# A change to a kernel

A Trainium2 kernel in raw Bass. Each change is traced through the code before it is run; then its result is given, and at the end why.

## The inputs

The reference program's inputs, by name, type and shape:

~~~text
x: float32 [4, 512, 128]
ctx_1024: float32 [4, 77, 128]
L0_ffn_gate_w: float32 [128, 8]
L0_ffn_bias: float32 [8]
L0_ffn_up_w: float32 [8, 128, 512]
L0_ffn_up_b: float32 [8, 512]
L0_ffn_down_w: float32 [8, 512, 128]
L0_ffn_down_b: float32 [8, 128]
L0_ffn_sw_up: float32 [128, 512]
L0_ffn_sb_up: float32 [512]
L0_ffn_sw_down: float32 [512, 128]
L0_ffn_sb_down: float32 [128]
~~~

## The kernel

This version passes the check below. Parts that the changes do not touch are left out, as marked.

~~~python
from contextlib import ExitStack
import concourse.bass as bass
from concourse import mybir
F32 = mybir.dt.float32
F16 = mybir.dt.float16
U32 = mybir.dt.uint32
ALU = mybir.AluOpType
ACT = mybir.ActivationFunctionType
AX_X = mybir.AxisListType.X
P = 128
B, S, H = 4, 512, 128
SMALL = 77
TILES = B * S // P
TPB = S // P
BLOCKS = 16
W = S // BLOCKS
STEPS = SMALL + BLOCKS - 1
LANES = B * BLOCKS
DIST_BOUNDS = 0, 8, 24, 48, STEPS
MASK_BOUNDS = 0, 24, 48, 66, 76, 84
MASK_STEPS = max(b - a for a, b in zip(MASK_BOUNDS, MASK_BOUNDS[1:]))
PATH_BOUNDS = STEPS, 64, 36, 8, 0
PAIRS = 2 * (W + 1)
PAD = BLOCKS - 1
PITCH = B * S
DRAM_ROWS = SMALL + 2 * PAD + (B - 1) * BLOCKS
BIG = 1e30
EPS = 1e-5
E, TOP = 8, 2
I = 4 * H
NCH = I // P
SLOTS = 2
HALVES = 2
ET = 2 * P
PARTS = ET // P
TILES_EACH = B * S // ET
EXPERT_TILES = -(-((TOP * B * S + E * (ET - 1)) // ET) // SLOTS) * SLOTS
ROUNDS = EXPERT_TILES // SLOTS
WSCALE = 256.0
OUT_SCALE = 0.1
def build(nc, x, ctx_in, gate_w, gate_b, up_w, up_b, down_w, down_b, sw_up, sb_up, sw_down, sb_down, out):
    with ExitStack() as stack:
        def sb(name, shape, dt=F32):
            return stack.enter_context(nc.sbuf_tensor(name, shape, dt))
        def sem(name):
            return stack.enter_context(nc.semaphore(name))
        banks = [stack.enter_context(nc.psum_tensor(f"bank{i}", [P, 512], F32)) for i in range(8)]
        arena_a = sb("arena_a", [P, STEPS * (W + 1)])
        arena_b = sb("arena_b", [P, (STEPS + 1) * (W + 1)])
        arena_c = sb("arena_c", [P, STEPS * (W + 1)])
# ... lines 51 to 55 left out
        arena_g = sb("arena_g", [P, (STEPS + 1) * PAIRS])
# ... lines 57 to 65 left out
        x_sb = sb("x_sb", [P, TILES, H])
# ... lines 67 to 69 left out
        eps = sb("eps", [P, 1])
        stats = sb("stats", [P, TILES, 6])
        mv = sb("mv", [P, TILES, 2])
        sd = sb("sd", [P, TILES])
        rstd = sb("rstd", [P, TILES])
        row_and_place = sb("row_and_place", [P, TILES, H + 1])
        y = row_and_place[:, :, 0:H]
        yT = arena_f[:, 0:B * S].rearrange("p (b s) -> p b s", s=S)
        ysqT = arena_f[:, B * S:2 * B * S].rearrange("p (b s) -> p b s", s=S)
# ... lines 79 to 83 left out
        x2 = sb("x2", [P, TILES, H])
# ... lines 85 to 103 left out
        top = sb("top", [P, TOP, TILES])
# ... lines 105 to 107 left out
        pick = sb("pick", [P, TOP, TILES, E])
        picked = sb("picked", [P, TILES, E], F16)
        denom = sb("denom", [P, TILES])
        weight = sb("weight", [P, TOP, TILES])
        part = sb("part", [P, TOP, TILES, E])
        gates = sb("gates", [P, TILES, E + 1])
        before = sb("before", [P, P], F16)
# ... lines 115 to 132 left out
        yT_hi = arena_a[:, 0:TILES * P // 2].bitcast(F16)
        yT_lo = arena_a[:, TILES * P // 2:TILES * P].bitcast(F16)
        by_token = arena_b[:, 0:TILES * H], arena_c[:, 0:TILES * H]
        acc = arena_d[:, 0:TILES * H]
        gatesT = ysqT[0:E + 1, :, :].rearrange("e b s -> e (b s)")
        def within(arena, start, shape, dt=F32):
            n = 1
            for m in shape:
                n *= m
            n = n // 2 if dt == F16 else n
            view = arena[:, start:start + n]
            view = view.bitcast(F16) if dt == F16 else view
            names = " ".join("abc"[:len(shape)])
            sizes = dict(zip("abc", shape))
            return view.rearrange(f"p ({names}) -> p {names}", **sizes), start + n
        x_flat = x_sb[:].rearrange("p n d -> p (n d)")
        total, at = within(x_flat, 0, (2, TPB, H))
        result, at = within(x_flat, at, (2, TPB, H))
        hid, at = within(arena_f, 0, (SLOTS, HALVES, I * PARTS // HALVES))
        hid_hi, at = within(arena_d, TILES * H, (SLOTS, HALVES, I * PARTS // HALVES), F16)
        shared_hi, at = within(arena_d, at, (2, NCH, S), F16)
        y_row, at = within(arena_d, at, (SLOTS, PARTS, H))
        xT_hi, at = within(arena_d, at, (SLOTS, ET), F16)
        xT_lo, at = within(arena_a, TILES * P, (SLOTS, ET), F16)
        hid_lo, at = within(arena_g, 0, (SLOTS, HALVES, I * PARTS // HALVES), F16)
        shared_g, at = within(arena_g, at, (2, S))
        shared_lo, at = within(arena_g, at, (2, NCH, S), F16)
        x_row, at = within(arena_g, at, (SLOTS, PARTS, H + 1))
        row_and_place2, at = within(arena_c, 0, (TILES, H + 1))
        zeros = sb("zeros", [P, H])
        pad_place = sb("pad_place", [P, EXPERT_TILES * PARTS])
        result_place = sb("result_place", [P, EXPERT_TILES * PARTS], U32)
        peak = sb("peak", [P, B, TPB])
        peak_eps = sb("peak_eps", [P, B, TPB])
        inv_peak = sb("inv_peak", [P, B, TPB])
        dist_dram = nc.dram_tensor("dist_dram", (DRAM_ROWS, PITCH), F32, kind="Internal")
        path_dram = nc.dram_tensor("path_dram", (DRAM_ROWS, PITCH), F32, kind="Internal")
        sorted_dram = nc.dram_tensor("sorted_dram", (EXPERT_TILES * ET, H + 1), F32, kind="Internal")
        expert_dram = nc.dram_tensor("expert_dram", (TOP * B * S + EXPERT_TILES * ET, H), F32, kind="Internal")
        x_in = [sem(f"x_in{b}") for b in range(B)]
        ctx_ld = sem("ctx_ld")
# ... lines 174 to 208 left out
        added_in_psum = sem("added_in_psum")
        x2_ready = sem("x2_ready")
# ... lines 211 to 218 left out
        stats2_ready = sem("stats2_ready")
        var2_ready = sem("var2_ready")
        sd2_ready = sem("sd2_ready")
        rstd2_ready = sem("rstd2_ready")
        y2_ready = sem("y2_ready")
        y2T_in_psum = sem("y2T_in_psum")
        y2T_hi_ready = sem("y2T_hi_ready")
        y2T_lo_ready = sem("y2T_lo_ready")
# ... lines 227 to 237 left out
        zeroed = sem("zeroed")
        scattered = sem("scattered")
        second_rows = sem("second_rows")
        place_kept = sem("place_kept")
# ... lines 242 to 244 left out
        xT_ready = sem("xT_ready")
        up_done = sem("up_done")
        gelu_done = sem("gelu_done")
# ... lines 248 to 250 left out
        y_row_ready = sem("y_row_ready")
# ... lines 252 to 256 left out
        s_down_done = sem("s_down_done")
        acc_ready = sem("acc_ready")
        by_token_in = [sem(f"by_token_in{b}") for b in range(B)]
        total_step = sem("total_step")
        tail = sem("tail")
        result_ready = sem("result_ready")
        out_done = [sem(f"out_done{i}") for i in range(2)]
        x_tiles = x.rearrange("b (n p) d -> b p n d", p=P)
        out_tiles = out.rearrange("b (n p) d -> b p n d", p=P)
        UP_BANK, XT_BANK, Y_BANK, S_UP_BANK, S_DOWN_BANK = 0, 4, 5, 6, 7
        S_UP_BANKS = 6, 3
        def batch_tiles(b):
            return slice(b * TPB, (b + 1) * TPB)
        def skewed(dram, s0, s1):
            return bass.AP(tensor=dram, offset=(PAD + s0 - (BLOCKS - 1)) * PITCH + B * S - W,
                           ap=[[PITCH - W, LANES], [PITCH, s1 - s0], [1, W]])
        def matrix_rows(dram, r0, r1, b0=0, b1=B):
            return bass.AP(tensor=dram, offset=(PAD + r0 + BLOCKS * b0) * PITCH + (B - 1 - b0) * S,
                           ap=[[PITCH, r1 - r0], [BLOCKS * PITCH - S, b1 - b0], [1, S]])
        def mask_views(s0, s1):
            odd, even = slice(2 * W + 1, 1, -2), slice(2 * W, 0, -2)
            return goes_on[:, s0:s1, odd], leaves[:, s0:s1, even], leaves[:, s0:s1, odd]
        block = stack.enter_context(nc.Block())
        @block.sync
        def _(sp):
            for b in range(B):
                sp.dma_start(x_sb[:, batch_tiles(b), :], x_tiles[b]).then_inc(x_in[b], 16)
            sp.wait_ge(big_ready, 1)
            for r0 in (-PAD, SMALL):
# ... lines 286 to 300 left out
            sp.dma_start(down_b_all[E:E + 1, :], sb_down.rearrange("(a d) -> a d", a=1)).then_inc(small_ld, 16)
            sp.wait_ge(ffn_const_ready, 1)
            pads = sorted_dram.ap().rearrange("(j p) d -> p j d", p=P)
            with nc.allow_non_contiguous_dma(reason="one number a row, while the warping runs"):
                sp.dma_start(pads[:, :, H:H + 1], pad_place[:].unsqueeze(2)).then_inc(zeroed, 16)
            sp.dma_start(pads[:, :, 0:H], zeros[:].unsqueeze(1).to_broadcast([P, EXPERT_TILES * PARTS, H])).then_inc(zeroed, 16)
            for e in range(E + 1):
                for m in range(2):
# ... lines 309 to 311 left out
                    if m == 0:
                        sp.dma_start(stage[:, 0, :], up_w[e] if e < E else sw_up).then_inc(stage_ld[0], 16)
                    else:
                        src = down_w[e] if e < E else sw_down
# ... lines 316 to 323 left out
            def load(j, k):
                rows = sorted_dram.ap()[bass.ds(j * ET, ET), :].rearrange("(n p) d -> p n d", p=P)
                sp.dma_start(x_row[:, k], rows).then_inc(x_row_in[k], 16)
            sp.wait_ge(scattered, 16 * TOP * TILES)
            for k in range(SLOTS):
                load(k, k)
# ... lines 330 to 348 left out
        def _(pool):
# ... lines 350 to 353 left out
            pool.affine_select(out=ident[:], in_=ident[:], compare_op=ALU.not_equal, fill=1.0, base=0,
                               pattern=[[-1, P]], channel_multiplier=1).then_inc(const_ready, 1)
            pool.memset(big[:], BIG).then_inc(big_ready, 1)
            pool.memset(best[:, :, 0], BIG)
# ... lines 358 to 360 left out
            for e in range(2):
                last = pool.affine_select(out=ends[:, e, :], in_=ends[:, e, :], compare_op=ALU.not_equal, fill=1.0,
                                          base=(e - 1) * (BLOCKS - 1), pattern=[[-BLOCKS, B]], channel_multiplier=1)
            last.then_inc(pads_ready, 1)
            pool.memset(goes_on[:, :, 2::2], 1.0)
            pool.memset(path[:, STEPS, :], 0.0)
# ... lines 367 to 376 left out
                      allow_small_or_imprecise_dtypes=True)
            pool.iota(row_and_place[:, :, H], pattern=[[P, TILES]], base=0, channel_multiplier=1,
                      allow_small_or_imprecise_dtypes=True)
            pool.iota(pad_place[:], pattern=[[P, EXPERT_TILES * PARTS]], base=TOP * B * S, channel_multiplier=1,
                      allow_small_or_imprecise_dtypes=True)
            pool.iota(tile_no[:], pattern=[[1, EXPERT_TILES]], base=0, channel_multiplier=0,
                      allow_small_or_imprecise_dtypes=True).then_inc(pool_step, 1)
            pool.wait_ge(pool_step, 3)
            pool.memset(carry_on[:, :, 0], 0.0)
            pool.affine_select(out=before[:], in_=before[:], compare_op=ALU.is_ge, fill=0.0, base=-1,
                               pattern=[[1, P]], channel_multiplier=-1).then_inc(ffn_const_ready, 1)
            pool.wait_ge(compared, 1)
            pool.memset(leaves[:, :, 0], 0.0)
            pool.memset(leaves[:, STEPS - 1, 1:2], 0.0).then_inc(marks_ready, 1)
            for k, (s0, s1) in enumerate(zip(MASK_BOUNDS, MASK_BOUNDS[1:])):
# ... lines 392 to 395 left out
                pool.wait_ge(compared, s1)
                pool.tensor_scalar(not_left, went_left, -1.0, 1.0, ALU.mult, ALU.add).then_inc(mask_ready, 1)
                pool.wait_ge(mask_ready, 3 * k + 1)
                pool.tensor_tensor(went_up, is_up[:, s0:s1], not_left, ALU.mult).then_inc(mask_ready, 1)
                pool.wait_ge(mask_ready, 3 * k + 2)
                pool.tensor_tensor(went_diag, not_left, went_up, ALU.subtract).then_inc(mask_ready, 1)
            pool.wait_ge(small_hi, 1)
            pool.tensor_tensor(gate_lo[:], gate_ld[:], gate_hi[:], ALU.subtract).then_inc(weights_ready, 1)
            for e in range(E + 1):
                cols = slice(e * I, (e + 1) * I)
                for m, (hi, lo) in enumerate(((up_hi, up_lo), (down_hi, down_lo))):
                    pool.wait_ge(halves_hi, 2 * e + m + 1)
                    pool.tensor_tensor(lo[:, cols], stage[:, m, :], hi[:, cols], ALU.subtract).then_inc(halves_lo, 1)
            pool.wait_ge(path_out, 16 * (len(PATH_BOUNDS) - 1))
            pool.iota(row_and_place2[:, :, H], pattern=[[P, TILES]], base=B * S, channel_multiplier=1,
                      allow_small_or_imprecise_dtypes=True).then_inc(second_rows, 1)
            for b in range(B):
                pool.wait_ge(y2_ready, b + 1)
                pool.tensor_copy(row_and_place2[:, batch_tiles(b), 0:H], y[:, batch_tiles(b), :]
                                 ).then_inc(second_rows, 1)
            pool.wait_ge(zeroed, 16 * 2)
            pool.wait_ge(slots_ready, 1)
            for k, src in enumerate((row_and_place, row_and_place2)):
# ... lines 419 to 424 left out
                    ).then_inc(scattered, 16)
            def keep_place(j):
                pool.wait_ge(x_row_in[j % SLOTS], 16 * (j // SLOTS + 1))
                pool.tensor_copy(result_place[:, j * PARTS:(j + 1) * PARTS], x_row[:, j % SLOTS, :, H]
                                 ).then_inc(place_kept, 1)
            ahead = 2 * SLOTS
            for j in range(ahead):
                keep_place(j)
            for j in range(EXPERT_TILES):
                if j + ahead < EXPERT_TILES:
                    keep_place(j + ahead)
                pool.wait_ge(place_kept, j + 1)
                pool.wait_ge(y_row_ready, j + 1)
                for n in range(PARTS):
                    place_of = result_place[:, j * PARTS + n:j * PARTS + n + 1]
                    pool.indirect_dma_start(
                        out=expert_dram.ap(), in_=y_row[:, j % SLOTS, n, :], in_offset=None,
                        out_offset=bass.IndirectOffsetOnAxis(ap=place_of, axis=0)
                    ).then_inc(y_row_out[j % SLOTS], 16)
        @block.scalar
        def _(act):
            act.dma_start(ctx_sb[:], ctx_in.rearrange("b i d -> i b d")).then_inc(ctx_ld, 16)
            act.wait_ge(ctx_ld, 16)
# ... lines 448 to 453 left out
            for b in range(B):
                t = batch_tiles(b)
                act.wait_ge(var_ready, b + 1)
                act.activation(sd[:, t], mv[:, t, 1], ACT.Sqrt, bias=eps[:]).then_inc(sd_ready, 1)
            for b in range(B):
                act.wait_ge(yT_in_psum, b + 1)
                act.activation(yT[:, b, :], banks[b][:], ACT.Copy).then_inc(yT_ready, 1)
                act.activation(ysqT[:, b, :], banks[b][:], ACT.Square).then_inc(yT_ready, 1)
            for b in range(B):
                act.wait_ge(d2_ready, b + 1)
                act.activation(dist[:, b, :], dist[:, b, :], ACT.Sqrt).then_inc(dist_ready, 1)
            act.wait_ge(small_ld, 16 * 6)
            act.mul(gate_ld[:], gate_ld[:], WSCALE).then_inc(scaled_ready, 1)
            act.wait_ge(biasT_in_psum, 1)
            act.activation(up_bias[:].rearrange("p e c -> p (e c)"), banks[0][:, 0:(E + 1) * NCH], ACT.Copy
                           ).then_inc(up_bias_ready, 1)
            act.wait_ge(scaled_ready, 1)
            act.activation(gate_hi[:], gate_ld[:], ACT.Copy).then_inc(small_hi, 1)
            for e in range(E + 1):
                cols = slice(e * I, (e + 1) * I)
                for m, hi in enumerate((up_hi, down_hi)):
                    n = 2 * e + m
                    act.wait_ge(stage_ld[m], 16 * (e + 1))
                    act.mul(stage[:, m, :], stage[:, m, :], WSCALE).then_inc(scaled_ready, 1)
                    act.wait_ge(scaled_ready, n + 2)
                    act.activation(hi[:, cols], stage[:, m, :], ACT.Copy).then_inc(halves_hi, 1)
            for s1, s0 in zip(PATH_BOUNDS, PATH_BOUNDS[1:]):
                act.wait_ge(path_ready, STEPS - s0)
                act.activation(path_cells[:, s0:s1, :], path[:, s0:s1, 2 * W:0:-2], ACT.Copy).then_inc(cells_ready, 1)
            for b in range(B):
                t = batch_tiles(b)
                act.wait_ge(var2_ready, b + 1)
                act.activation(sd[:, t], mv[:, t, 1], ACT.Sqrt, bias=eps[:]).then_inc(sd2_ready, 1)
            for b in range(B):
                act.wait_ge(y2T_in_psum, b + 1)
                act.activation(yT_hi[:, b * S:(b + 1) * S], banks[4 + b][:], ACT.Copy).then_inc(y2T_hi_ready, 1)
            act.wait_ge(logits_ready, 1)
            act.activation(score[:], logits[:], ACT.Sigmoid).then_inc(score_ready, 1)
            act.wait_ge(gatesT_in_psum, 1)
            for b in range(B):
                act.activation(gatesT[:, b * S:(b + 1) * S], banks[b][0:E + 1, :], ACT.Copy).then_inc(gatesT_ready, 1)
            def shared():
                for n in range(B * NCH):
                    act.wait_ge(s_up_done, n + 1)
                    if n >= 2:
                        act.wait_ge(s_hid_ready, n - 1)
                    act.activation(shared_g[:, n % 2, :], banks[S_UP_BANKS[n % 2]][:], ACT.Gelu,
                                   bias=up_bias[:, E, n % NCH:n % NCH + 1], scale=1.0 / WSCALE).then_inc(s_gelu_done, 1)
            def x_high(j, k):
                act.wait_ge(xT_in_psum, j + 1)
                act.activation(xT_hi[:, k, :], banks[XT_BANK][:, 0:ET], ACT.Copy).then_inc(xT_hi_ready, 1)
            def gelu(j, k, first=False):
                for m in range(HALVES):
                    act.wait_ge(up_done, j * HALVES + (m + 1))
                    if not first:
                        act.wait_ge(hid_ready, j * HALVES + (m + 1 - SLOTS * HALVES))
                    for q in range(NCH // HALVES):
                        cols = slice(q * ET, (q + 1) * ET)
                        bias = tile_bias[:, bass.ds(j, 1), m * (NCH // HALVES) + q]
                        last = act.activation(hid[:, k, m, cols], banks[UP_BANK + HALVES * k + m][:, cols], ACT.Gelu,
                                              bias=bias, scale=1.0 / WSCALE)
                    last.then_inc(gelu_done, 1)
            def y_copy(j, k, i, first=False):
                act.wait_ge(y_done, j + 1)
                if not first:
                    act.wait_ge(y_row_out[k], i * (16 * PARTS))
                act.activation(y_row[:, k].rearrange("p n d -> p (n d)"), banks[Y_BANK][:, 0:PARTS * H], ACT.Copy
                               ).then_inc(y_row_ready, 1)
            shared()
            for k in range(SLOTS):
                x_high(k, k)
# ... lines 525 to 539 left out
                j = EXPERT_TILES - SLOTS + k
                y_copy(j - SLOTS, k, ROUNDS - 2)
                gelu(j, k)
            for k in range(SLOTS):
                y_copy(EXPERT_TILES - SLOTS + k, k, ROUNDS - 1)
        @block.tensor
        def _(pe):
            pe.wait_ge(const_ready, 1)
            pe.wait_ge(ctx_ld, 16)
            for b in range(B):
                mm = pe.transpose(banks[7][:, b * SMALL:(b + 1) * SMALL], ctx_sb[:, b, :], ident[0:SMALL, 0:SMALL])
            mm.then_inc(ctxT_in_psum, 1)
            for b in range(B):
                for n in range(TPB):
                    pe.wait_ge(y_ready, b * TPB + n + 1)
                    mm = pe.transpose(banks[b][:, n * P:(n + 1) * P], y[:, b * TPB + n, :], ident[:])
                mm.then_inc(yT_in_psum, 1)
            pe.wait_ge(ctxT_ready, 1)
            for b in range(B):
# ... lines 559 to 597 left out
            def three_passes(o, a_hi, a_lo, b_hi, b_lo, start, stop):
                pe.matmul(o, a_hi, b_hi, start=start, stop=False)
                pe.matmul(o, a_hi, b_lo, start=False, stop=False)
                return pe.matmul(o, a_lo, b_hi, start=False, stop=stop)
            def shared_up(b, c):
                n = b * NCH + c
                if n == 1:
                    pe.wait_ge(gatesT_ready, B)
                if n >= 2:
                    pe.wait_ge(s_gelu_done, n - 1)
                w = slice(E * I + c * P, E * I + (c + 1) * P)
                t = slice(b * S, (b + 1) * S)
                three_passes(banks[S_UP_BANKS[n % 2]][:], up_hi[:, w], up_lo[:, w], yT_hi[:, t], yT_lo[:, t],
                             True, True).then_inc(s_up_done, 1)
            def shared_down(b, n):
                if n == 0:
                    pe.wait_ge(s_hid_ready, (b + 1) * NCH)
                    if b:
                        pe.wait_ge(acc_ready, b)
                o = banks[S_DOWN_BANK][:, n * H:(n + 1) * H]
                t = b * TPB + n
# ... lines 619 to 624 left out
                if n == TPB - 1:
                    mm.then_inc(s_down_done, 1)
            def shared():
                for b in range(B + 1):
                    for n in range(NCH):
                        if b < B:
                            shared_up(b, n)
                        if b:
                            shared_down(b - 1, n)
            expert_reg = [pe.alloc_register(f"expert{k}") for k in range(SLOTS)]
            def turn(j, k, r, first=False):
                pe.wait_ge(x_row_in[k], (r + 1) * 16)
                if not first:
                    pe.wait_ge(xT_ready, j)
                for n in range(PARTS):
                    mm = pe.transpose(banks[XT_BANK][:, n * P:(n + 1) * P], x_row[:, k, n, 0:H], ident[:])
                mm.then_inc(xT_in_psum, 1)
            def up(j, k, first=False):
                pe.reg_load(expert_reg[k], tile_expert[0:1, bass.ds(j, 1)])
                e = pe.snap(expert_reg[k], min_val=0, max_val=E - 1)
                pe.wait_ge(xT_ready, j + 1)
                for m in range(HALVES):
                    if not first:
                        pe.wait_ge(gelu_done, j * HALVES + (m + 1 - SLOTS * HALVES))
                    for q in range(NCH // HALVES):
                        c = m * (NCH // HALVES) + q
                        o = banks[UP_BANK + HALVES * k + m][:, q * ET:(q + 1) * ET]
                        w = bass.ds(e * I + c * P, P)
                        mm = three_passes(o, up_hi[:, w], up_lo[:, w], xT_hi[:, k, :], xT_lo[:, k, :], True, True)
                    mm.then_inc(up_done, 1)
            def down(j, k, first=False):
                e = pe.snap(expert_reg[k], min_val=0, max_val=E - 1)
                pe.wait_ge(hid_ready, j * HALVES + HALVES)
                if not first:
                    pe.wait_ge(y_row_ready, j)
                for n in range(PARTS):
                    for c in range(NCH):
                        w = bass.ds(e * I + c * P, P)
                        m, q = c // (NCH // HALVES), c % (NCH // HALVES)
                        h = slice(q * ET + n * P, q * ET + (n + 1) * P)
                        mm = three_passes(banks[Y_BANK][:, n * H:(n + 1) * H], hid_hi[:, k, m, h], hid_lo[:, k, m, h],
                                          down_hi[:, w], down_lo[:, w], c == 0, c == NCH - 1)
                mm.then_inc(y_done, 1)
            shared()
            pe.wait_ge(table_ready, 1)
            for k in range(SLOTS):
                turn(k, k, 0, first=(k == 0))
            for k in range(SLOTS):
                up(k, k, first=True)
                turn(SLOTS + k, k, 1)
            for k in range(SLOTS):
                down(k, k, first=(k == 0))
                up(SLOTS + k, k)
                turn(2 * SLOTS + k, k, 2)
            with pe.Fori(2, ROUNDS - 1) as i:
# ... lines 680 to 683 left out
                    turn(j + SLOTS, k, i + 1)
            for k in range(SLOTS):
                down(EXPERT_TILES - 2 * SLOTS + k, k)
                up(EXPERT_TILES - SLOTS + k, k)
            for k in range(SLOTS):
                down(EXPERT_TILES - SLOTS + k, k)
        @block.vector
        def _(dve):
            def norm_stats(src, b, stats_sem, var_sem):
                for n in range(b * TPB, (b + 1) * TPB):
                    ins = dve.bn_stats(stats[:, n, :], src[:, n, :])
                ins.then_inc(stats_sem, 1)
                dve.wait_ge(stats_sem, b + 1)
                for n in range(b * TPB, (b + 1) * TPB):
                    ins = dve.bn_aggr(mv[:, n, :], stats[:, n, :])
                ins.then_inc(var_sem, 1)
            def norm_apply(src, b, sd_sem, rstd_sem, y_sem):
                t = batch_tiles(b)
                dve.wait_ge(sd_sem, b + 1)
                dve.reciprocal(rstd[:, t], sd[:, t]).then_inc(rstd_sem, 1)
                dve.wait_ge(rstd_sem, b + 1)
                for n in range(b * TPB, (b + 1) * TPB):
                    ins = dve.tensor_scalar(y[:, n, :], src[:, n, :], mv[:, n, 0:1], rstd[:, n:n + 1],
                                            ALU.subtract, ALU.mult)
                    if y_sem is y_ready:
                        ins.then_inc(y_sem, 1)
                if y_sem is not y_ready:
                    ins.then_inc(y_sem, 1)
# ... lines 712 to 763 left out
            for n, s in enumerate(reversed(range(STEPS))):
# ... lines 765 to 773 left out
                dve.wait_ge(back_inputs_ready, 2 * (n + 1))
                dve.tensor_tensor_scan(path[:, s, 0:PAIRS - 1], goes_on[:, s, 0:PAIRS - 1], inflow[:, 0:PAIRS - 1],
                                       edge[:, s % 2:s % 2 + 1], ALU.mult, ALU.max).then_inc(path_ready, 1)
            for b in range(B):
                t = batch_tiles(b)
                dve.wait_ge(added_in_psum, b + 1)
                dve.tensor_tensor(x2[:, t, :].rearrange("p n d -> p (n d)"), banks[b][:],
                                  x_sb[:, t, :].rearrange("p n d -> p (n d)"), ALU.add).then_inc(x2_ready, 1)
                dve.wait_ge(x2_ready, b + 1)
                norm_stats(x2, b, stats2_ready, var2_ready)
            for b in range(B):
                norm_apply(x2, b, sd2_ready, rstd2_ready, y2_ready)
            for b in range(B):
                dve.wait_ge(y2T_hi_ready, b + 1)
                dve.tensor_tensor(yT_lo[:, b * S:(b + 1) * S], banks[4 + b][:], yT_hi[:, b * S:(b + 1) * S],
                                  ALU.subtract).then_inc(y2T_lo_ready, 1)
            def per_tile(v):
                return v.unsqueeze(2).to_broadcast([P, TILES, E])
            def per_expert(v):
                return v.unsqueeze(1).to_broadcast([P, TILES, E])
            def each_tile(v, n=TILES):
                return v.unsqueeze(2).to_broadcast([P, E, n])
            steps = [0]
            def routed(ins):
                steps[0] += 1
                ins.then_inc(route, 1)
                dve.wait_ge(route, steps[0])
            dve.wait_ge(logits_in_psum, 1)
            dve.scalar_tensor_tensor(logits[:], banks[0][:, 0:TILES * E].rearrange("p (n e) -> p n e", e=E),
                                     1.0 / WSCALE, per_expert(gate_b_sb[:]), ALU.mult, ALU.add).then_inc(logits_ready, 1)
            dve.wait_ge(score_ready, 1)
            for k, sc in enumerate((score, score2)):
# ... lines 806 to 810 left out
                if k == 0:
                    routed(dve.scalar_tensor_tensor(score2[:], pick[:, 0], -4.0, score[:], ALU.mult, ALU.add))
            dve.tensor_tensor(picked[:], pick[:, 0], pick[:, 1], ALU.add).then_inc(picked_ready, 1)
            routed(dve.scalar_tensor_tensor(denom[:], top[:, 0, :], 1e-6, top[:, 1, :], ALU.add, ALU.add))
            routed(dve.reciprocal(denom[:], denom[:]))
            for k in range(TOP):
                routed(dve.tensor_tensor(weight[:, k, :], top[:, k, :], denom[:], ALU.mult))
            dve.wait_ge(ranks_in_psum, 1)
            routed(dve.tensor_copy(in_tile[:], banks[5][:, 0:P].rearrange("p (n e) -> p e n", e=E)))
            routed(dve.tensor_tensor_scan(running[:].rearrange("p e n -> p (e n)"),
# ... lines 821 to 833 left out
            routed(dve.tensor_reduce(slot_f[:], part[:], AX_X, ALU.add))
            dve.tensor_copy(slot[:], slot_f[:].rearrange("p k n -> p (k n)")).then_inc(slots_ready, 1)
            for k in range(TOP):
                routed(dve.scalar_tensor_tensor(part[:, k], pick[:, k], WSCALE, per_tile(weight[:, k, :]),
                                                ALU.mult, ALU.mult))
            dve.tensor_tensor(gates[:, :, 0:E], part[:, 0], part[:, 1], ALU.add).then_inc(gates_ready, 1)
            def every_tile(v):
                return v.unsqueeze(1).to_broadcast([P, EXPERT_TILES, E])
# ... lines 842 to 853 left out
            def shared():
                for b in range(B + 1):
                    for c in range(NCH if b < B else 0):
                        n = b * NCH + c
                        dve.wait_ge(s_gelu_done, n + 1)
                        if b >= 2:
                            dve.wait_ge(s_down_done, b - 1)
                        dve.tensor_copy(shared_hi[:, b % 2, c, :], shared_g[:, n % 2, :]).then_inc(s_hi_ready, 1)
                        dve.wait_ge(s_hi_ready, n + 1)
                        dve.tensor_tensor(shared_lo[:, b % 2, c, :], shared_g[:, n % 2, :], shared_hi[:, b % 2, c, :],
                                          ALU.subtract).then_inc(s_hid_ready, 1)
                    if b:
                        done = b - 1
                        dve.wait_ge(s_down_done, done + 1)
                        dve.tensor_copy(acc[:, done * S:(done + 1) * S], banks[S_DOWN_BANK][:]).then_inc(acc_ready, 1)
            def x_low(j, k):
                dve.wait_ge(xT_hi_ready, j + 1)
                dve.tensor_tensor(xT_lo[:, k, :], banks[XT_BANK][:, 0:ET], xT_hi[:, k, :], ALU.subtract
                                  ).then_inc(xT_ready, 1)
            def hidden_halves(j, k, first=False):
                for m in range(HALVES):
                    dve.wait_ge(gelu_done, j * HALVES + (m + 1))
                    if m == 0 and not first:
                        dve.wait_ge(y_done, j - 1)
                    dve.tensor_copy(hid_hi[:, k, m, :], hid[:, k, m, :]).then_inc(hid_hi_ready, 1)
                    dve.wait_ge(hid_hi_ready, j * HALVES + (m + 1))
                    dve.tensor_tensor(hid_lo[:, k, m, :], hid[:, k, m, :], hid_hi[:, k, m, :], ALU.subtract
                                      ).then_inc(hid_ready, 1)
# ... lines 882 to 891 left out
            for k in range(SLOTS):
                hidden_halves(EXPERT_TILES - SLOTS + k, k)
            for b in range(B):
                tot, tsteps = total[:, b % 2], b * TOP * TPB
                dve.wait_ge(acc_ready, b + 1)
                dve.wait_ge(by_token_in[b], 16 * TOP)
                for k in range(TOP):
                    if k:
                        dve.wait_ge(total_step, tsteps + k * TPB)
                    for n in range(TPB):
                        t = b * TPB + n
                        prev = tot[:, n, :] if k else acc[:, t * H:(t + 1) * H]
                        dve.scalar_tensor_tensor(tot[:, n, :], by_token[k][:, t * H:(t + 1) * H],
                                                 weight[:, k, t:t + 1], prev, ALU.mult, ALU.add).then_inc(total_step, 1)
                dve.wait_ge(total_step, tsteps + TOP * TPB)
                dve.tensor_reduce(peak[:, b, :], tot, AX_X, ALU.max, apply_absolute_value=True).then_inc(tail, 1)
                dve.wait_ge(tail, 4 * b + 1)
                dve.tensor_scalar(peak_eps[:, b, :], peak[:, b, :], OUT_SCALE / WSCALE, 1e-6, ALU.mult, ALU.add
                                  ).then_inc(tail, 1)
                dve.wait_ge(tail, 4 * b + 2)
                dve.reciprocal(peak[:, b, :], peak_eps[:, b, :]).then_inc(tail, 1)
                dve.wait_ge(tail, 4 * b + 3)
                dve.tensor_scalar(inv_peak[:, b, :], peak[:, b, :], OUT_SCALE / WSCALE, None, ALU.mult
                                  ).then_inc(tail, 1)
                dve.wait_ge(tail, 4 * b + 4)
                if b >= 2:
                    dve.wait_ge(out_done[b % 2], 16 * (b // 2))
                for n in range(TPB):
# ... lines 920 to 922 left out
_INS = ["x", "ctx_1024"] + ["L0_ffn_" + n for n in ("gate_w", "bias", "up_w", "up_b", "down_w", "down_b",
                                                   "sw_up", "sb_up", "sw_down", "sb_down")]
def kernel(**inputs):
# ... lines 926 to 930 left out
    for name in _INS:
        a = np.ascontiguousarray(inputs[name])
        arrays[f"in_{name}"] = a
        args.append(nc.dram_tensor(f"in_{name}", a.shape, mybir.dt.from_np(a.dtype), kind="ExternalInput").ap())
    args.append(nc.dram_tensor("out_0", (B, S, H), F32, kind="ExternalOutput").ap())
# ... lines 936 to 939 left out
~~~

## The check

Each version is built for the chip and then run in the instruction-level simulator with its race detector on. The run must end, and the outputs must be finite and agree with the reference within bounds. A version can fail by a data race, a semaphore race, a deadlock, NaN or inf, wrong values, a read of memory that it has not written, or a refusal by the build. The simulator fills memory that was never written with NaN and refuses most reads of bytes that still belong to an earlier tile.

## Change 1, to the kernel above

~~~diff
--- before.py
+++ after.py
@@ -72,7 +72,8 @@
         mv = sb("mv", [P, TILES, 2])
         sd = sb("sd", [P, TILES])
         rstd = sb("rstd", [P, TILES])
-        row_and_place = sb("row_and_place", [P, TILES, H + 1])
+        shift = sb("shift", [P, TILES])
+        row_and_place = sb("row_and_place", [P, TILES, H + 2])
         y = row_and_place[:, :, 0:H]
         yT = arena_f[:, 0:B * S].rearrange("p (b s) -> p b s", s=S)
         ysqT = arena_f[:, B * S:2 * B * S].rearrange("p (b s) -> p b s", s=S)
@@ -108,7 +109,6 @@
         pick = sb("pick", [P, TOP, TILES, E])
         picked = sb("picked", [P, TILES, E], F16)
         denom = sb("denom", [P, TILES])
-        weight = sb("weight", [P, TOP, TILES])
         part = sb("part", [P, TOP, TILES, E])
         gates = sb("gates", [P, TILES, E + 1])
         before = sb("before", [P, P], F16)
@@ -157,17 +157,19 @@
         hid_lo, at = within(arena_g, 0, (SLOTS, HALVES, I * PARTS // HALVES), F16)
         shared_g, at = within(arena_g, at, (2, S))
         shared_lo, at = within(arena_g, at, (2, NCH, S), F16)
-        x_row, at = within(arena_g, at, (SLOTS, PARTS, H + 1))
-        row_and_place2, at = within(arena_c, 0, (TILES, H + 1))
+        x_row, at = within(arena_g, at, (SLOTS, PARTS, H + 2))
+        row_and_place2, at = within(arena_c, 0, (TILES, H + 2))
+        weight = row_and_place[:, :, H + 1], row_and_place2[:, :, H + 1]
         zeros = sb("zeros", [P, H])
-        pad_place = sb("pad_place", [P, EXPERT_TILES * PARTS])
+        pad_place = sb("pad_place", [P, EXPERT_TILES * PARTS, 2])
+        result_weight = sb("result_weight", [P, EXPERT_TILES * PARTS])
         result_place = sb("result_place", [P, EXPERT_TILES * PARTS], U32)
         peak = sb("peak", [P, B, TPB])
         peak_eps = sb("peak_eps", [P, B, TPB])
         inv_peak = sb("inv_peak", [P, B, TPB])
         dist_dram = nc.dram_tensor("dist_dram", (DRAM_ROWS, PITCH), F32, kind="Internal")
         path_dram = nc.dram_tensor("path_dram", (DRAM_ROWS, PITCH), F32, kind="Internal")
-        sorted_dram = nc.dram_tensor("sorted_dram", (EXPERT_TILES * ET, H + 1), F32, kind="Internal")
+        sorted_dram = nc.dram_tensor("sorted_dram", (EXPERT_TILES * ET, H + 2), F32, kind="Internal")
         expert_dram = nc.dram_tensor("expert_dram", (TOP * B * S + EXPERT_TILES * ET, H), F32, kind="Internal")
         x_in = [sem(f"x_in{b}") for b in range(B)]
         ctx_ld = sem("ctx_ld")
@@ -220,6 +222,7 @@
         var2_ready = sem("var2_ready")
         sd2_ready = sem("sd2_ready")
         rstd2_ready = sem("rstd2_ready")
+        shift_ready = sem("shift_ready")
         y2_ready = sem("y2_ready")
         y2T_in_psum = sem("y2T_in_psum")
         y2T_hi_ready = sem("y2T_hi_ready")
@@ -257,14 +260,15 @@
         s_down_done = sem("s_down_done")
         acc_ready = sem("acc_ready")
         by_token_in = [sem(f"by_token_in{b}") for b in range(B)]
-        total_step = sem("total_step")
+        pair_ready = sem("pair_ready")
         tail = sem("tail")
         result_ready = sem("result_ready")
         out_done = [sem(f"out_done{i}") for i in range(2)]
         x_tiles = x.rearrange("b (n p) d -> b p n d", p=P)
         out_tiles = out.rearrange("b (n p) d -> b p n d", p=P)
-        UP_BANK, XT_BANK, Y_BANK, S_UP_BANK, S_DOWN_BANK = 0, 4, 5, 6, 7
+        UP_BANK, XT_BANK, S_DOWN_BANK = 0, 4, 7
         S_UP_BANKS = 6, 3
+        Y_BANKS = 5, 6
         def batch_tiles(b):
             return slice(b * TPB, (b + 1) * TPB)
         def skewed(dram, s0, s1):
@@ -301,8 +305,8 @@
             sp.dma_start(down_b_all[E:E + 1, :], sb_down.rearrange("(a d) -> a d", a=1)).then_inc(small_ld, 16)
             sp.wait_ge(ffn_const_ready, 1)
             pads = sorted_dram.ap().rearrange("(j p) d -> p j d", p=P)
-            with nc.allow_non_contiguous_dma(reason="one number a row, while the warping runs"):
-                sp.dma_start(pads[:, :, H:H + 1], pad_place[:].unsqueeze(2)).then_inc(zeroed, 16)
+            with nc.allow_non_contiguous_dma(reason="two numbers a row, while the warping runs"):
+                sp.dma_start(pads[:, :, H:H + 2], pad_place[:]).then_inc(zeroed, 16)
             sp.dma_start(pads[:, :, 0:H], zeros[:].unsqueeze(1).to_broadcast([P, EXPERT_TILES * PARTS, H])).then_inc(zeroed, 16)
             for e in range(E + 1):
                 for m in range(2):
@@ -377,7 +381,8 @@
                       allow_small_or_imprecise_dtypes=True)
             pool.iota(row_and_place[:, :, H], pattern=[[P, TILES]], base=0, channel_multiplier=1,
                       allow_small_or_imprecise_dtypes=True)
-            pool.iota(pad_place[:], pattern=[[P, EXPERT_TILES * PARTS]], base=TOP * B * S, channel_multiplier=1,
+            pool.memset(pad_place[:, :, 1], 0.0)
+            pool.iota(pad_place[:, :, 0], pattern=[[P, EXPERT_TILES * PARTS]], base=TOP * B * S, channel_multiplier=1,
                       allow_small_or_imprecise_dtypes=True)
             pool.iota(tile_no[:], pattern=[[1, EXPERT_TILES]], base=0, channel_multiplier=0,
                       allow_small_or_imprecise_dtypes=True).then_inc(pool_step, 1)
@@ -425,6 +430,7 @@
                     ).then_inc(scattered, 16)
             def keep_place(j):
                 pool.wait_ge(x_row_in[j % SLOTS], 16 * (j // SLOTS + 1))
+                pool.tensor_copy(result_weight[:, j * PARTS:(j + 1) * PARTS], x_row[:, j % SLOTS, :, H + 1])
                 pool.tensor_copy(result_place[:, j * PARTS:(j + 1) * PARTS], x_row[:, j % SLOTS, :, H]
                                  ).then_inc(place_kept, 1)
             ahead = 2 * SLOTS
@@ -441,6 +447,11 @@
                         out=expert_dram.ap(), in_=y_row[:, j % SLOTS, n, :], in_offset=None,
                         out_offset=bass.IndirectOffsetOnAxis(ap=place_of, axis=0)
                     ).then_inc(y_row_out[j % SLOTS], 16)
+            for b in range(B):
+                cols = slice(b * S, (b + 1) * S)
+                pool.wait_ge(by_token_in[b], 16 * TOP)
+                pool.tensor_tensor(by_token[0][:, cols], by_token[0][:, cols], by_token[1][:, cols], ALU.add
+                                   ).then_inc(pair_ready, 1)
         @block.scalar
         def _(act):
             act.dma_start(ctx_sb[:], ctx_in.rearrange("b i d -> i b d")).then_inc(ctx_ld, 16)
@@ -480,13 +491,21 @@
             for s1, s0 in zip(PATH_BOUNDS, PATH_BOUNDS[1:]):
                 act.wait_ge(path_ready, STEPS - s0)
                 act.activation(path_cells[:, s0:s1, :], path[:, s0:s1, 2 * W:0:-2], ACT.Copy).then_inc(cells_ready, 1)
-            for b in range(B):
-                t = batch_tiles(b)
-                act.wait_ge(var2_ready, b + 1)
-                act.activation(sd[:, t], mv[:, t, 1], ACT.Sqrt, bias=eps[:]).then_inc(sd2_ready, 1)
-            for b in range(B):
-                act.wait_ge(y2T_in_psum, b + 1)
-                act.activation(yT_hi[:, b * S:(b + 1) * S], banks[4 + b][:], ACT.Copy).then_inc(y2T_hi_ready, 1)
+            for b in range(B + 2):
+                if b < B:
+                    t = batch_tiles(b)
+                    act.wait_ge(var2_ready, b + 1)
+                    act.activation(sd[:, t], mv[:, t, 1], ACT.Sqrt, bias=eps[:]).then_inc(sd2_ready, 1)
+                if 0 < b <= B:
+                    act.wait_ge(shift_ready, b)
+                    for t in range((b - 1) * TPB, b * TPB):
+                        last = act.activation(y[:, t, :], x2[:, t, :], ACT.Identity, bias=shift[:, t:t + 1],
+                                              scale=rstd[:, t:t + 1])
+                    last.then_inc(y2_ready, 1)
+                if b > 1:
+                    act.wait_ge(y2T_in_psum, b - 1)
+                    act.activation(yT_hi[:, (b - 2) * S:(b - 1) * S], banks[4 + b - 2][:], ACT.Copy
+                                   ).then_inc(y2T_hi_ready, 1)
             act.wait_ge(logits_ready, 1)
             act.activation(score[:], logits[:], ACT.Sigmoid).then_inc(score_ready, 1)
             act.wait_ge(gatesT_in_psum, 1)
@@ -517,8 +536,10 @@
                 act.wait_ge(y_done, j + 1)
                 if not first:
                     act.wait_ge(y_row_out[k], i * (16 * PARTS))
-                act.activation(y_row[:, k].rearrange("p n d -> p (n d)"), banks[Y_BANK][:, 0:PARTS * H], ACT.Copy
-                               ).then_inc(y_row_ready, 1)
+                for n in range(PARTS):
+                    last = act.activation(y_row[:, k, n], banks[Y_BANKS[k]][:, n * H:(n + 1) * H], ACT.Copy,
+                                          scale=result_weight[:, bass.ds(j * PARTS + n, 1)])
+                last.then_inc(y_row_ready, 1)
             shared()
             for k in range(SLOTS):
                 x_high(k, k)
@@ -540,6 +561,7 @@
                 j = EXPERT_TILES - SLOTS + k
                 y_copy(j - SLOTS, k, ROUNDS - 2)
                 gelu(j, k)
+            act.wait_ge(place_kept, EXPERT_TILES)
             for k in range(SLOTS):
                 y_copy(EXPERT_TILES - SLOTS + k, k, ROUNDS - 1)
         @block.tensor
@@ -639,30 +661,25 @@
                 for n in range(PARTS):
                     mm = pe.transpose(banks[XT_BANK][:, n * P:(n + 1) * P], x_row[:, k, n, 0:H], ident[:])
                 mm.then_inc(xT_in_psum, 1)
-            def up(j, k, first=False):
+            def up(j, k):
                 pe.reg_load(expert_reg[k], tile_expert[0:1, bass.ds(j, 1)])
                 e = pe.snap(expert_reg[k], min_val=0, max_val=E - 1)
-                pe.wait_ge(xT_ready, j + 1)
                 for m in range(HALVES):
-                    if not first:
-                        pe.wait_ge(gelu_done, j * HALVES + (m + 1 - SLOTS * HALVES))
                     for q in range(NCH // HALVES):
                         c = m * (NCH // HALVES) + q
                         o = banks[UP_BANK + HALVES * k + m][:, q * ET:(q + 1) * ET]
                         w = bass.ds(e * I + c * P, P)
                         mm = three_passes(o, up_hi[:, w], up_lo[:, w], xT_hi[:, k, :], xT_lo[:, k, :], True, True)
                     mm.then_inc(up_done, 1)
-            def down(j, k, first=False):
+            def down(j, k):
                 e = pe.snap(expert_reg[k], min_val=0, max_val=E - 1)
                 pe.wait_ge(hid_ready, j * HALVES + HALVES)
-                if not first:
-                    pe.wait_ge(y_row_ready, j)
                 for n in range(PARTS):
                     for c in range(NCH):
                         w = bass.ds(e * I + c * P, P)
                         m, q = c // (NCH // HALVES), c % (NCH // HALVES)
                         h = slice(q * ET + n * P, q * ET + (n + 1) * P)
-                        mm = three_passes(banks[Y_BANK][:, n * H:(n + 1) * H], hid_hi[:, k, m, h], hid_lo[:, k, m, h],
+                        mm = three_passes(banks[Y_BANKS[k]][:, n * H:(n + 1) * H], hid_hi[:, k, m, h], hid_lo[:, k, m, h],
                                           down_hi[:, w], down_lo[:, w], c == 0, c == NCH - 1)
                 mm.then_inc(y_done, 1)
             shared()
@@ -670,10 +687,10 @@
             for k in range(SLOTS):
                 turn(k, k, 0, first=(k == 0))
             for k in range(SLOTS):
-                up(k, k, first=True)
+                up(k, k)
                 turn(SLOTS + k, k, 1)
             for k in range(SLOTS):
-                down(k, k, first=(k == 0))
+                down(k, k)
                 up(SLOTS + k, k)
                 turn(2 * SLOTS + k, k, 2)
             with pe.Fori(2, ROUNDS - 1) as i:
@@ -684,6 +701,8 @@
                     turn(j + SLOTS, k, i + 1)
             for k in range(SLOTS):
                 down(EXPERT_TILES - 2 * SLOTS + k, k)
+                if k == SLOTS - 1:
+                    pe.wait_ge(xT_ready, EXPERT_TILES)
                 up(EXPERT_TILES - SLOTS + k, k)
             for k in range(SLOTS):
                 down(EXPERT_TILES - SLOTS + k, k)
@@ -774,15 +793,21 @@
                 dve.wait_ge(back_inputs_ready, 2 * (n + 1))
                 dve.tensor_tensor_scan(path[:, s, 0:PAIRS - 1], goes_on[:, s, 0:PAIRS - 1], inflow[:, 0:PAIRS - 1],
                                        edge[:, s % 2:s % 2 + 1], ALU.mult, ALU.max).then_inc(path_ready, 1)
-            for b in range(B):
-                t = batch_tiles(b)
-                dve.wait_ge(added_in_psum, b + 1)
-                dve.tensor_tensor(x2[:, t, :].rearrange("p n d -> p (n d)"), banks[b][:],
-                                  x_sb[:, t, :].rearrange("p n d -> p (n d)"), ALU.add).then_inc(x2_ready, 1)
-                dve.wait_ge(x2_ready, b + 1)
-                norm_stats(x2, b, stats2_ready, var2_ready)
-            for b in range(B):
-                norm_apply(x2, b, sd2_ready, rstd2_ready, y2_ready)
+            for b in range(B + 1):
+                if b < B:
+                    t = batch_tiles(b)
+                    dve.wait_ge(added_in_psum, b + 1)
+                    dve.tensor_tensor(x2[:, t, :].rearrange("p n d -> p (n d)"), banks[b][:],
+                                      x_sb[:, t, :].rearrange("p n d -> p (n d)"), ALU.add).then_inc(x2_ready, 1)
+                    dve.wait_ge(x2_ready, b + 1)
+                    norm_stats(x2, b, stats2_ready, var2_ready)
+                if b:
+                    t = batch_tiles(b - 1)
+                    dve.wait_ge(sd2_ready, b)
+                    dve.reciprocal(rstd[:, t], sd[:, t]).then_inc(rstd2_ready, 1)
+                    dve.wait_ge(rstd2_ready, b)
+                    dve.scalar_tensor_tensor(shift[:, t], mv[:, t, 0], -1.0, rstd[:, t], ALU.mult, ALU.mult
+                                             ).then_inc(shift_ready, 1)
             for b in range(B):
                 dve.wait_ge(y2T_hi_ready, b + 1)
                 dve.tensor_tensor(yT_lo[:, b * S:(b + 1) * S], banks[4 + b][:], yT_hi[:, b * S:(b + 1) * S],
@@ -814,7 +839,7 @@
             routed(dve.scalar_tensor_tensor(denom[:], top[:, 0, :], 1e-6, top[:, 1, :], ALU.add, ALU.add))
             routed(dve.reciprocal(denom[:], denom[:]))
             for k in range(TOP):
-                routed(dve.tensor_tensor(weight[:, k, :], top[:, k, :], denom[:], ALU.mult))
+                routed(dve.tensor_tensor(weight[k], top[:, k, :], denom[:], ALU.mult))
             dve.wait_ge(ranks_in_psum, 1)
             routed(dve.tensor_copy(in_tile[:], banks[5][:, 0:P].rearrange("p (n e) -> p e n", e=E)))
             routed(dve.tensor_tensor_scan(running[:].rearrange("p e n -> p (e n)"),
@@ -834,7 +859,7 @@
             routed(dve.tensor_reduce(slot_f[:], part[:], AX_X, ALU.add))
             dve.tensor_copy(slot[:], slot_f[:].rearrange("p k n -> p (k n)")).then_inc(slots_ready, 1)
             for k in range(TOP):
-                routed(dve.scalar_tensor_tensor(part[:, k], pick[:, k], WSCALE, per_tile(weight[:, k, :]),
+                routed(dve.scalar_tensor_tensor(part[:, k], pick[:, k], WSCALE, per_tile(weight[k]),
                                                 ALU.mult, ALU.mult))
             dve.tensor_tensor(gates[:, :, 0:E], part[:, 0], part[:, 1], ALU.add).then_inc(gates_ready, 1)
             def every_tile(v):
@@ -892,28 +917,22 @@
             for k in range(SLOTS):
                 hidden_halves(EXPERT_TILES - SLOTS + k, k)
             for b in range(B):
-                tot, tsteps = total[:, b % 2], b * TOP * TPB
-                dve.wait_ge(acc_ready, b + 1)
-                dve.wait_ge(by_token_in[b], 16 * TOP)
-                for k in range(TOP):
-                    if k:
-                        dve.wait_ge(total_step, tsteps + k * TPB)
-                    for n in range(TPB):
-                        t = b * TPB + n
-                        prev = tot[:, n, :] if k else acc[:, t * H:(t + 1) * H]
-                        dve.scalar_tensor_tensor(tot[:, n, :], by_token[k][:, t * H:(t + 1) * H],
-                                                 weight[:, k, t:t + 1], prev, ALU.mult, ALU.add).then_inc(total_step, 1)
-                dve.wait_ge(total_step, tsteps + TOP * TPB)
+                tot = total[:, b % 2]
+                flat = tot.rearrange("p n d -> p (n d)")
+                dve.wait_ge(pair_ready, b + 1)
+                dve.tensor_tensor(flat, by_token[0][:, b * S:(b + 1) * S], acc[:, b * S:(b + 1) * S], ALU.add
+                                  ).then_inc(tail, 1)
+                dve.wait_ge(tail, 5 * b + 1)
                 dve.tensor_reduce(peak[:, b, :], tot, AX_X, ALU.max, apply_absolute_value=True).then_inc(tail, 1)
-                dve.wait_ge(tail, 4 * b + 1)
+                dve.wait_ge(tail, 5 * b + 2)
                 dve.tensor_scalar(peak_eps[:, b, :], peak[:, b, :], OUT_SCALE / WSCALE, 1e-6, ALU.mult, ALU.add
                                   ).then_inc(tail, 1)
-                dve.wait_ge(tail, 4 * b + 2)
+                dve.wait_ge(tail, 5 * b + 3)
                 dve.reciprocal(peak[:, b, :], peak_eps[:, b, :]).then_inc(tail, 1)
-                dve.wait_ge(tail, 4 * b + 3)
+                dve.wait_ge(tail, 5 * b + 4)
                 dve.tensor_scalar(inv_peak[:, b, :], peak[:, b, :], OUT_SCALE / WSCALE, None, ALU.mult
                                   ).then_inc(tail, 1)
-                dve.wait_ge(tail, 4 * b + 4)
+                dve.wait_ge(tail, 5 * b + 5)
                 if b >= 2:
                     dve.wait_ge(out_done[b % 2], 16 * (b // 2))
                 for n in range(TPB):
~~~

### Trace

1. Inventory.
   - Buffers: `shift` is new; `row_and_place`, `row_and_place2`, `x_row` and `sorted_dram` widen to H+2; `weight` becomes column H+1 of the two row buffers; `pad_place` gains an axis; `result_weight` is new.
   - Semaphores and names: `shift_ready` is new, `total_step` becomes `pair_ready`, `Y_BANK` becomes `Y_BANKS = 5, 6`, and `S_UP_BANK` goes.
   - SP writes two columns per pad row. Pool adds a memset, a weight copy in `keep_place`, and a final pair add.
   - ACT merges the sd loop with the y and yT_hi work. `y_copy` scales by `result_weight`, and one `place_kept` wait is added.
   - PE loses the `xT_ready` and `gelu_done` waits in `up` and the `y_row_ready` wait in `down`, and gains one `xT_ready` wait.
   - DVE pipelines the second norm, and the tail counts five per batch.

2. Shapes. EXPERT_TILES = 6136 // 256 = 23, rounded up to a multiple of `SLOTS`, 24, so there are 48 pad columns. `pads[:, :, H:H+2]` is [128,48,2], and `pad_place[:]` matches. `arena_c` holds 92·33 = 3036 words, and `row_and_place2` needs 16·130 = 2080. In `arena_g` (93·66 = 6138), `hid_lo` ends at 1024, `shared_g` at 2048, `shared_lo` at 4096 and `x_row` at 4616. All fit. Net SBUF growth is a few hundred bytes.

3. Pad bytes. `pool.memset(pad_place[:, :, 1], 0.0)` and the iota of column 0 come before the `affine_select` that increments `ffn_const_ready` on the same queue. SP waits for it before the DMA. Pad rows therefore carry weight 0.

4. Do the weights reach the scattered rows? DVE writes `weight[k]` inside `routed(...)`, which waits for its own completion. `slots_ready` comes later, and Pool waits `pool.wait_ge(slots_ready, 1)` before the scatter. The scatter's source slice is left out. Column H+1 is disjoint from the y columns and from the iota column, so the concurrent Pool copies touch other bytes. `by_token[1]` later overwrites this area, but only after experts whose path follows DVE's reads for `gates`.

5. Second norm, cross-engine loop by hand.
   - DVE b=0: x2, stats, `var2_ready`=1. ACT b=0: sd(0), `sd2_ready`=1.
   - DVE b=1: stats(1), then `wait_ge(sd2_ready, 1)`, rstd, shift, `shift_ready`=1. ACT b=1: `var2_ready`≥2, sd(1), `shift_ready`≥1, y(0), `y2_ready`=1.
   - ACT b=2 needs `var2_ready`≥3 and `shift_ready`≥2, both from DVE b=2, then `y2T_in_psum`≥1.
   - DVE b=4 supplies `shift_ready`=4, ACT b=4 writes y(3), and ACT b=5 drains `y2T_in_psum`≥4.

   No cycle appears in the printed waits. The old DVE loop finished all four additions before any `y2_ready`, so the in-order PE has all additions ahead of the transposes.

6. Are y's operands and values right? `shift` = mean·(-1)·rstd, and ACT computes x2·rstd + shift. The Trainium skill's ScalarE page gives `func(scale * in + bias)` and allows [128,1] pointers for both. `shift_ready` follows rstd through the `rstd2_ready` wait, and x2 is ordered by `x2_ready` then `var2_ready`. The earlier y readers on PE finished before `yT_in_psum`, which ACT awaited.

7. Does an earlier `y2_ready` or an earlier yT_hi write hit live arena bytes? yT_hi into `arena_a` follows `y2T_in_psum`≥1, hence every addition on PE. Pool's y copies into `arena_c` can now precede the last addition. However, its iota already wrote across that buffer with only `path_out` awaited, so nothing printed depends on the later time.

8. `up` without `xT_ready`. `up(0)` follows `turn(1)`, which waits `xT_ready`≥1. `up(1)` follows `turn(2)`, which waits 2. `up(2)` follows `turn(3)` and its wait for 3. In general `up(j)` follows `turn(j+1)`, which waits j+1. `up(22)` has `turn(23)` before it (waits 23). `up(23)` has none, and `pe.wait_ge(xT_ready, EXPERT_TILES)` supplies 24.

9. `up` without `gelu_done`. `up(j)` needs gelu(j-2) done, count 2(j-2)+2. `down(j-2)` comes just before and waits `hid_ready` ≥ 2(j-2)+2, and each such increment follows the matching gelu. The initial `up(0)` and `up(1)` had no such wait before. `up(1)` reaches bank 3, which the shared path also uses. `turn(2)` waits `xT_ready`≥2, whose x_high lies behind ACT's `shared()`.

10. `down` without `y_row_ready`. Tile j now uses bank 5 or 6, last read by y_copy(j-2). `down(j)` waits `hid_ready` ≥ 2j+2, so gelu(j) is done. The printed epilogue has `y_copy(j - SLOTS, k, ROUNDS - 2)` before `gelu(j, k)` on ACT, and the Trainium skill calls that queue strict FIFO. The same ordering in lines 525 to 539 is left out. For bank 6, `down(1)` follows gelu(1), which follows all shared activations, so the shared use is over. Adjacent tiles no longer share a bank.

11. Who orders `result_weight` before ACT reads it? Pool writes it ahead of the copy that increments `place_kept`, but an ordinary `y_copy` has no direct wait. Its `y_row_out[k]` wait proves the scatter of j-2. Another path is `y_done` j+1, from `down(j)`, which follows `turn(j+2)` on PE, and that waits for the x_row load of j+2. That load overwrites the slot Pool reads for tile j; its wait is in left-out lines, but slot reuse requires Pool's earlier column-H copy to be finished, and the weight copy precedes it. For j=0, `turn(2)` precedes `down(0)`; for j=21, `turn(23)` precedes `down(21)`. Tiles 22 and 23 have no successor load, and `act.wait_ge(place_kept, EXPERT_TILES)` covers them.

12. Can that wait deadlock? keep_place(23) runs at Pool's j=19, before that iteration waits for y_row 19; the previous one needs y_copy(18). ACT issues both before the final wait. It is reachable.

13. Operand legality of `y_copy`. A per-partition scale pointer with a dynamic column matches the ScalarE scale form, and `tile_bias` already uses a dynamic column as bias. Input is fp32 PSUM, output SBUF. Two activations cover both 128-column parts, and the last one increments.

14. Pool pair add. It follows `by_token_in[b]` ≥ 32, uses SBUF only, and works in place. DVE waits `pair_ready` ≥ b+1. Arithmetic: acc + (w0·y0 + w1·y1), the former sum with each weight applied once.

15. DVE no longer waits `acc_ready`. acc was written by DVE. Later DVE work waits on later increments of its own, such as `hid_hi_ready`, and DVE is FIFO, so the writes have finished. Tail increments per batch are add, reduce, peak_eps, reciprocal and inv_peak, and the waits 5b+1 to 5b+5 match. For b=3 the waits run 16 to 20. The result multiply is in left-out lines.

16. Weighing. No certain fault emerges. The riskiest access is ACT's read of `result_weight`, closed by the successor load's chain and finally by `act.wait_ge(place_kept, EXPERT_TILES)`. Residual doubt rests in left-out ordering around the loops. The forecast is a pass.

Verdict before the run: it passes the check (chance of passing: 85 in 100).

### Result

The version passed the check.

## Why change 1 passed

A near version failed with a data race:

~~~text
RaceCondition: Single-core race (core 0)
READ(result_weight) without proper synchronization with prior op WRITE(result_weight) which is Pool instruction #193, but this READ is only synchronized with Pool instructions through #190.
Prior Instruction I-625 :  PL TensorCopy wait:S[x_row_in0]>=192 out=[dt.float32@result_weight_set+44:[[48, 128], [1, 2]]] in=[dt.float32@arena_g_set+4225:[[6138, 128], [130, 2]]] 
Current Instruction I-1120 : ACT Activation wait:S[y_row_out0]>=352 out=[dt.float32@arena_d_set+5120:[[6072, 128], [1, 128]]] in=[dt.float32@bank5_set:[[512, 128], [1, 128]], 0, dt.float32@result_weight_set+44:[[48, 128], [1, 1]], 0] func=ActivationFunctionType.Copy 
~~~

From that version to this one:

~~~diff
--- before.py
+++ after.py
@@ -562,4 +562,5 @@
                 y_copy(j - SLOTS, k, ROUNDS - 2)
                 gelu(j, k)
+            act.wait_ge(place_kept, EXPERT_TILES)
             for k in range(SLOTS):
                 y_copy(EXPERT_TILES - SLOTS + k, k, ROUNDS - 1)
~~~

The easiest place to break is ACT's new read of `result_weight` as the `scale` of `y_copy`. Pool writes those columns in `keep_place`, ahead of the copy that increments `place_kept`.

Before the last two tiles, an indirect chain orders the pair. `down(j)` follows `turn(j+2)` on PE, and that needs the load of tile j+2. The load reuses the slot Pool reads, likely after waiting for `place_kept`; that wait is left out. Tiles 22 and 23 have no later load.

The near version lacked `act.wait_ge(place_kept, EXPERT_TILES)`, and its message names that edge. Pool's write at `result_weight_set+44`, with `x_row_in0>=192` = 16·12, is tile 22's weight copy. ACT's read with `y_row_out0>=352` = 11·32 is `y_copy(22)`. It was ordered only through Pool #190, while the write was #193; #190 is likely tile 21's place copy. The `y_row_out` wait proves tile 20's scatter, not tile 22's copy.

The added line requires all 24 place copies, and each follows its weight copy on Pool. The deciding rule comes from the message and the code: a reader needs a synchronised chain to the writer's completion. The passing run settles nothing about the chip; the near version on a chip is not run.

The trace in hindsight. The forecast was right. Step 11 decided it: it singled out tiles 22 and 23, the tiles without a successor load, and quoted the line that covers them. The near version's message confirms that gap for tile 22; it says nothing of tile 23. Step 12's reachability also holds: `keep_place(23)` is issued at j=19, before that iteration's wait for tile 19's y row.



Step 11's chain for tiles 0 to 21 rested on the left-out wait before each reload; steps 4, 5 and 10 also leaned on left-out lines. The pass settles these doubts in the simulator only.

To carry over. When a change makes an engine read a value that another engine saves from a reused slot, check the final tiles separately: the ordering that comes from the slot's next load ends when there is no next load.
